# Second stage: transposing the x1 tokens with block transposes on the Vector engine instead of through PSUM on the Tensor engine

A Trainium2 kernel in raw Bass, reviewed for correctness before it was run.

## The reference

~~~python
import numpy as np
import jax
import jax.numpy as jnp
def _softmax(x, axis=-1):
    return jax.nn.softmax(x, axis=axis)
def _gelu(x):
    return jax.nn.gelu(x, approximate=True)
def _silu(x):
    return jax.nn.silu(x)
def _sigmoid(x):
    return jax.nn.sigmoid(x)
def _layernorm(x, axis=-1, eps=1e-05):
    m = jnp.mean(x, axis=axis, keepdims=True)
    v = jnp.var(x, axis=axis, keepdims=True)
    return (x - m) / jnp.sqrt(v + eps)
def _scatter_add(tgt, idx, src, axis=0):
    return tgt.at[idx].add(src)
def _segment_sum(src, seg, n):
    return jax.ops.segment_sum(src, seg, n)
kernel_name = 'mk_seq_postln_d1_jaxref_r4_20a0b9'
def setup_inputs(seed: int=0):
    np.random.seed(seed)
    _w = jnp.asarray
    def _L0_attn_setup():
        import jax, jax.numpy as jnp
        import numpy as np
        HIDDEN = 512
        KEY = 512
        EPS = 1e-05
        key = jax.random.key(seed)
        k1, k2, k3 = jax.random.split(key, 3)
        B, S = (4, 512)
        x = jax.random.normal(k1, (B, S, HIDDEN), dtype=jnp.float32)
        bq = 1.0 / np.sqrt(HIDDEN)
        qkv = jax.random.uniform(k2, (HIDDEN, KEY * 3), minval=-bq, maxval=bq, dtype=jnp.float32)
        bo = 1.0 / np.sqrt(KEY)
        o_proj = jax.random.uniform(k3, (KEY, HIDDEN), minval=-bo, maxval=bo, dtype=jnp.float32)
        gamma = jnp.ones((HIDDEN,), dtype=jnp.float32)
        beta = jnp.zeros((HIDDEN,), dtype=jnp.float32)
        return {'x': x, 'qkv': qkv, 'o_proj': o_proj, 'gamma': gamma, 'beta': beta}
    _L0_attn_in = _L0_attn_setup()
    def _L0_ffn_setup():
        import jax, jax.numpy as jnp
        import numpy as np
        TOP_K = 2
        key = jax.random.key(seed)
        ks = jax.random.split(key, 5)
        B, S, D, INTER, E = (4, 512, 512, 512, 8)
        x = jax.random.normal(ks[0], (B, S, D), dtype=jnp.float32)
        w1 = jax.random.normal(ks[1], (INTER, D), dtype=jnp.float32) * (1.0 / np.sqrt(D))
        w3 = jax.random.normal(ks[2], (INTER, INTER), dtype=jnp.float32) * (1.0 / np.sqrt(INTER))
        w2 = jax.random.normal(ks[3], (D, INTER), dtype=jnp.float32) * (1.0 / np.sqrt(INTER))
        wr = jax.random.normal(ks[4], (E, D), dtype=jnp.float32) * (1.0 / np.sqrt(D))
        return {'x': x, 'w1': w1, 'w3': w3, 'w2': w2, 'wr': wr}
    _L0_ffn_in = _L0_ffn_setup()
    _d = {'L0_attn_x': _L0_attn_in['x'], 'L0_attn_qkv': _L0_attn_in['qkv'], 'L0_attn_o_proj': _L0_attn_in['o_proj'], 'L0_attn_gamma': _L0_attn_in['gamma'], 'L0_attn_beta': _L0_attn_in['beta'], 'L0_ffn_w1': _L0_ffn_in['w1'], 'L0_ffn_w3': _L0_ffn_in['w3'], 'L0_ffn_w2': _L0_ffn_in['w2'], 'L0_ffn_wr': _L0_ffn_in['wr']}
    _x0 = _d['L0_attn_x']
    _d['L0_attn_x'] = jax.random.normal(jax.random.fold_in(jax.random.key(seed), 1), (4, 2048, 512), dtype=_x0.dtype)
    del _x0
    return _d
def reference(L0_attn_x, L0_attn_qkv, L0_attn_o_proj, L0_attn_gamma, L0_attn_beta, L0_ffn_w1, L0_ffn_w3, L0_ffn_w2, L0_ffn_wr):
    def _L0_attn_ref(x, qkv, o_proj, gamma, beta):
        import jax, jax.numpy as jnp
        import numpy as np
        HIDDEN = 512
        KEY = 512
        EPS = 1e-05
        residual = x
        mu = jnp.mean(x, axis=-1, keepdims=True)
        var = jnp.mean((x - mu) ** 2, axis=-1, keepdims=True)
        x_norm = (x - mu) / jnp.sqrt(var + EPS) * gamma + beta
        q = x_norm @ qkv[:, :KEY]
        k = x_norm @ qkv[:, KEY:2 * KEY]
        v = x_norm @ qkv[:, 2 * KEY:]
        scale = 1.0 / jnp.sqrt(jnp.float32(KEY))
        scores = jnp.einsum('bsk,btk->bst', q, k) * scale
        S_len = x.shape[1]
        causal = jnp.tril(jnp.ones((S_len, S_len), dtype=bool))
        scores = jnp.where(causal[None], scores, -jnp.inf)
        attn = jax.nn.softmax(scores, axis=-1)
        out = attn @ v
        out = out @ o_proj
        return out + residual
    def _L0_ffn_ref(x, w1, w3, w2, wr):
        import jax, jax.numpy as jnp
        import numpy as np
        TOP_K = 2
        B, S, D = x.shape
        xr = x.reshape(-1, D)
        route_probs = jax.nn.softmax(xr @ wr.T, axis=-1)
        routes_k, indices_k = jax.lax.top_k(route_probs, TOP_K)
        gates = routes_k / jnp.sum(routes_k, axis=-1, keepdims=True)
        h = jax.nn.silu(xr @ w1.T)
        h = jax.nn.silu(h @ w3.T)
        h = h @ w2.T
        out = jnp.zeros_like(xr)
        for k in range(TOP_K):
            out = out.at[indices_k[:, k]].add(gates[:, k:k + 1] * h)
        return out.reshape(B, S, D)
    x = L0_attn_x
    x = _layernorm(x + _L0_attn_ref(x, L0_attn_qkv, L0_attn_o_proj, L0_attn_gamma, L0_attn_beta), axis=-1)
    x = _layernorm(x + _L0_ffn_ref(x, L0_ffn_w1, L0_ffn_w3, L0_ffn_w2, L0_ffn_wr), axis=-1)
    return x
_drawn_inputs = setup_inputs
def setup_inputs(seed=0):
    import zlib
    import numpy as np
    out = dict(_drawn_inputs(seed))
    spreads = {'L0_attn_gamma': (1.0, 0.6), 'L0_attn_beta': (0.0, 0.504)}
    factors = {'L0_attn_qkv': 3.067, 'L0_attn_o_proj': 2.912, 'L0_ffn_w1': 8.0, 'L0_ffn_wr': 8.0}
    for name, (base, spread) in spreads.items():
        noise = np.random.default_rng([zlib.crc32(name.encode()), seed]).standard_normal(out[name].shape)
        drawn = base * np.exp(spread * noise) if base else spread * noise
        out[name] = jnp.asarray(drawn.astype(out[name].dtype))
    for name, factor in factors.items():
        out[name] = (out[name] * factor).astype(out[name].dtype)
    return out
~~~

## The kernel before

This version passed the check below.

Parts that the change does not touch are left out, as marked.

~~~python
from contextlib import ExitStack
import concourse.bass as bass
from concourse import mybir
from concourse.alu_op_type import AluOpType as ALU
F32 = mybir.dt.float32
F32R = mybir.dt.float32r
BF16 = mybir.dt.bfloat16
U32 = mybir.dt.uint32
ACT = mybir.ActivationFunctionType
AX = mybir.AxisListType
P = 128
D = 512
DC = D // P
EPS = 1e-5
MASKED = -3.0e38
E = 8
TOP_K = 2
DMA = 16
def attention_mlp(nc, x, wq_t, wk_t, wv_t, wo, gamma, beta, w1_t, w3_t, w2_t, wr_t, out):
    B, S = 4, x.shape[0] // 4
    TILES = S // P
    GROUP = 4
    GROUPS = TILES // GROUP
    SCALE = float(D) ** -0.5
# ... lines 25 to 30 left out
    SLOTS = 4
    USES = TILES // SLOTS
    BEFORE = [sum(chunks(u) for u in range(t)) for t in range(TILES + 1)]
    CHUNKS = BEFORE[TILES]
    x1_scratch = nc.dram_tensor("x1_scratch", [B * S, D], F32, kind="Internal").ap()
    with ExitStack() as whole:
        def sb(name, shape, dt=F32, ctx=whole):
            return ctx.enter_context(nc.sbuf_tensor(name, shape, dt))
        def sem(name):
            return whole.enter_context(nc.semaphore(name))
        psum = whole.enter_context(nc.psum_tensor("psum", [P, 8, 512], F32))
# ... lines 42 to 88 left out
        ATTN = 6
        XBANK = 7
# ... lines 91 to 94 left out
        PARTS = (slice(0, 1), slice(1, DC))
# ... lines 96 to 134 left out
        PAIRS = TILES // 2
        FIRST_PAIRS = 3
        PEELED = 2
        XUNITS = 4
        def turn_bank(n):
            return TURN0 + n % 2
        TURNS = []
        for t in range(TILES):
# ... lines 143 to 145 left out
                TURNS += [("v", t + 1 + j) for j in range(GROUP)]
            TURNS += [("p", t, c) for c in range(chunks(t))]
        def turn_use(t, c):
            return TURNS.index(("p", t, c))
        def v_use(tile):
            return TURNS.index(("v", tile))
        NG = B * S // (GROUP * P)
        stage2 = ExitStack()
        whole.enter_context(stage2)
        x1_in = sb("x1_in", [P, 2, GROUP, D], F32, stage2)
        x1t_hi = sb("x1t_hi", [P, DC, GROUP * P], F32R, stage2)
        x1t_lo = sb("x1t_lo", [P, DC, GROUP * P], F32R, stage2)
        h1_hi = sb("h1_hi", [P, DC, GROUP * P], F32R, stage2)
        h1_lo = sb("h1_lo", [P, DC, GROUP * P], F32R, stage2)
        wr_s = sb("wr_s", [P, DC, P], F32R, stage2)
        gates_s = sb("gates_s", [P, GROUP, P], F32R, stage2)
        h2_hi = sb("h2_hi", [P, 2, D], F32R, stage2)
        h2_lo = sb("h2_lo", [P, 2, D], F32R, stage2)
        wr_raw = sb("wr_raw", [P, DC, E], F32, stage2)
        taken = 2 * GROUP * D + 4 * DC * GROUP * P + DC * P + GROUP * P + 4 * D + DC * E
        sb("not_yet_free", [P, 2 * DC * S - taken + (1 + SLOTS) * D + 64], F32, stage2)
        act_f = sb("act_f", [P, 2, D], F32, stage2)
        logits_t = sb("logits_t", [P, GROUP * P], F32, stage2)
        fold_rows = sb("fold_rows", [P, P], F32, stage2)
        expert_f = sb("expert_f", [P, GROUP, E], F32, stage2)
        euler = sb("euler", [P, GROUP, E], F32, stage2)
        logits = sb("logits", [P, GROUP, E], F32, stage2)
        lmax = sb("lmax", [P, GROUP], F32, stage2)
        shifted = sb("shifted", [P, GROUP, E], F32, stage2)
        expo = sb("expo", [P, GROUP, E], F32, stage2)
        esum = sb("esum", [P, GROUP], F32, stage2)
# ... lines 177 to 196 left out
        LOGIT = 4
        LOGIT_T = 5
        ACC = 7
        FINAL = 6
# ... lines 201 to 211 left out
        wr_split = sem("wr_split")
        x1_loaded = [sem(f"x1_loaded{i}") for i in range(2)]
        x1_turned = sem("x1_turned")
        x1t_hi_ready = sem("x1t_hi_ready")
        x1t_ready = sem("x1t_ready")
        h1_product = sem("h1_product")
        h1_hi_ready = sem("h1_hi_ready")
        h1_ready = sem("h1_ready")
        h2_product = sem("h2_product")
        h2_hi_ready = sem("h2_hi_ready")
        h2_ready = sem("h2_ready")
        logits_product = sem("logits_product")
# ... lines 224 to 240 left out
        def fold_bank(n):
            return n if n < 7 else 3
        def h2_bank(n):
            return (n + 2) % 4
        def split_product(pe, bank, ws, w_lo, ms, m_lo_, first, last, n=512):
            o = psum[:, bank, 0:n]
            pe.matmul(o, ws, ms, start=first, stop=False, skip_group_check=True)
            pe.matmul(o, w_lo, ms, start=False, stop=False, skip_group_check=True)
            return pe.matmul(o, ws, m_lo_, start=False, stop=last, skip_group_check=True)
        block = whole.enter_context(nc.Block())
        start_at_one = [*out_stored, out_ready, shift_ready, xt_ready, affine_ready, probs_turned, pv_done, probs_ready, pt_ready,
                        attn_read, h2_ready, h1_hi_ready, h2_hi_ready, logits_copied]
        @block.sync
        def _(sp):
            for s in start_at_one:
                sp.sem_inc(s, 1)
            weights = [w.rearrange("(c p) n -> p c n", p=P) for w in (wq_t, wk_t, wv_t, wo)]
            for pair in range(2):
                for part, c in enumerate(PARTS):
                    for i in (2 * pair, 2 * pair + 1):
                        sp.dma_start(raw[i][:, c, :], weights[i][:, c, :]).then_inc(weights_loaded[i][part], DMA)
                if pair == 0:
                    sp.dma_start(gamma_sb[:], gamma).then_inc(affine_loaded, DMA)
                    sp.dma_start(beta_sb[:], beta).then_inc(affine_loaded, DMA)
            def store_x1(b, t):
                sp.wait_ge(x1_ready, b * TILES + t + 1)
                sp.dma_start(x1_scratch[bass.ds(b * S + t * P, P), :], tok[:, t % SLOTS, :]).then_inc(x1_stored[t % SLOTS], DMA)
            def store_out(b, t):
                sp.wait_ge(out_ready, 1 + b * TILES + t + 1)
                sp.dma_start(out[bass.ds(b * S + t * P, P), :], tok[:, t % SLOTS, :]).then_inc(out_stored[t % SLOTS], DMA)
            def tile(b, t, before=True):
                slot = t % SLOTS
                sp.wait_ge(out_stored[slot], 1 + (b * USES + t // SLOTS) * DMA)
                sp.dma_start(tok[:, slot, :], x[bass.ds(b * S + t * P, P), :]).then_inc(res_loaded[slot], DMA)
                if t >= 2:
                    store_x1(b, t - 2)
# ... lines 277 to 282 left out
            for t in range(3):
                tile(0, t, before=False)
            with sp.Fori(0, B - 1) as b:
                for t in range(3, TILES):
                    tile(b, t)
# ... lines 288 to 294 left out
                store_out(B - 1, t)
            for i in range(SLOTS):
                sp.wait_ge(x1_stored[i], B * USES * DMA)
            sp.wait_ge(pv_done, 1 + B * CHUNKS)
            sp.dma_start(w2_sb[:], w2_t.rearrange("(c p) n -> p c n", p=P)).then_inc(w2_loaded, DMA)
            sp.dma_start(rows[:], x1_scratch[0:E, :]).then_inc(rows_loaded, DMA)
            with sp.Fori(1, NG // 2) as h:
                for s in range(2):
                    sp.wait_ge(x1_turned, (2 * h - 1 + s) * DC)
                    sp.dma_start(x1_in[:, s], x1_scratch[bass.ds((2 * h + s) * 512, 512), :].rearrange("(t p) d -> p t d", p=P)).then_inc(x1_loaded[s], DMA)
            store_out(B - 1, TILES - 1)
            sp.wait_ge(rows_ready, 1)
            for i in range(SLOTS):
                sp.wait_ge(out_stored[i], 1 + B * USES * DMA)
            sp.dma_start(out[0:E, :], rows_out[:]).then_inc(rows_stored, DMA)
            sp.wait_ge(rows_stored, DMA)
        @block.gpsimd
        def _(pool):
            pool.memset(ident[:], 0.0).then_inc(consts_memset, 1)
            pool.memset(ident_bf[:], 0.0).then_inc(consts_memset, 1)
            pool.memset(mask_bf[:], 0.0).then_inc(consts_memset, 1)
            pool.wait_ge(consts_memset, 3)
            for m in (ident, ident_bf):
                pool.affine_select(out=m[:], in_=m[:], compare_op=ALU.not_equal, fill=1.0, base=0,
                                   pattern=[[-1, P]], channel_multiplier=1).then_inc(consts_ready, 1)
# ... lines 320 to 337 left out
            def norm_behind(b, t, a=0, z=2):
# ... lines 339 to 342 left out
                scale_and_shift(a, z, rstd_ready, n * 3, shift_ready)
            def tile(b, t, last=False, before=True):
                g, k = t // GROUP, t % GROUP
                pool.wait_ge(res_loaded[t % SLOTS], (b * USES + t // SLOTS + 1) * DMA)
# ... lines 347 to 370 left out
            for t in range(PEELED):
                tile(0, t, before=False)
            with pool.Fori(0, B - 1) as b:
                batch(b, False)
            batch(B - 1, True)
            pool.wait_ge(scores_ready, B * CHUNKS)
            for buffer in (wr_s, gates_s, h2_hi, h2_lo):
# ... lines 378 to 386 left out
            pool.iota(expert_f[:], pattern=[[0, GROUP], [1, E]], base=0, channel_multiplier=0,
                      allow_small_or_imprecise_dtypes=True).then_inc(iota_ready, 1)
            pool.memset(euler[:], 2.718281828459045).then_inc(euler_ready, 1)
            pool.wait_ge(euler_ready, 1)
# ... lines 391 to 401 left out
        def _(act):
            def weights_to_hi(pair, chunks_=range(DC)):
                for c in chunks_:
                    for i in (2 * pair, 2 * pair + 1):
                        act.wait_ge(weights_loaded[i][min(c, 1)], DMA)
                        act.activation(raw_hi[i][:, c, :], raw[i][:, c, :], ACT.Copy).then_inc(weights_hi, 1)
            def fold_to_hi(pair):
                for n in range(pair * DC, (pair + 1) * DC):
                    act.wait_ge(fold_done, n + 1)
                    act.activation((m_hi, wvo_hi)[pair][:, n % DC, :], psum[:, fold_bank(n), :], ACT.Copy).then_inc(fold_hi, 1)
            def load_x(b, pair):
                for slot in range(2):
                    act.dma_start(xin[:, slot, :], x[bass.ds(b * S + (2 * pair + slot) * P, P), :]).then_inc(x_loaded[slot], DMA)
            def turn_x(b, g, u, more=True):
                n = g * XUNITS + u
                act.wait_ge(xt_ready, 1 + b * (GROUPS * XUNITS) + n)
# ... lines 418 to 428 left out
            def project_g(b, g):
                for j in range(DC):
                    act.wait_ge(g_projected, b * (GROUPS * DC) + g * DC + j + 1)
                    act.activation(g_hi[:, j, :], psum[:, j, :], ACT.Copy).then_inc(g_hi_ready, 1)
            def normalise(slot, o, y):
                return act.activation(o, y, ACT.Identity, bias=shift[:, slot:slot + 1], scale=rstd[:, slot:slot + 1])
            def norm_x(b, pair):
# ... lines 436 to 438 left out
            def norm_behind(b, t, slots=(0, 1)):
# ... lines 440 to 443 left out
                if 1 in slots:
                    slot = (t - 1) % SLOTS
                    act.wait_ge(x1_stored[slot], (b * USES + (t - 1) // SLOTS + 1) * DMA)
                    y = tok[:, slot, :]
                    normalise(1, y, y).then_inc(out_ready, 1)
            def project_v(b, tile):
                act.wait_ge(v_projected, b * TILES + tile + 1)
                act.activation(v_hi[:, tile, :], psum[:, turn_bank(v_use(tile)), :], ACT.Copy).then_inc(v_hi_ready, 1)
            def exp(b, t, c):
                if c == 0:
# ... lines 454 to 466 left out
            def turn_probs(b, t, c):
# ... lines 468 to 470 left out
                w = width(t, c)
                act.activation(pt_hi[:, n % 2, 0:w], psum[:, turn_bank(turn_use(t, c)), 0:w], ACT.Copy).then_inc(pt_hi_ready, 1)
            def load_w13(j):
                for n in (j, j + 1):
                    w = (w1_t, w3_t)[n // DC]
                    act.dma_start(xin[:, n % 2, :], w[n % DC * P:(n % DC + 1) * P, :]).then_inc(w13_loaded[n % 2], DMA)
            def split_w13(j):
                for n in (j, j + 1):
                    act.wait_ge(w13_loaded[n % 2], (n // 2 + 1) * DMA)
                    act.activation((w1_hi, w3_hi)[n // DC][:, n % DC, :], xin[:, n % 2, :], ACT.Copy).then_inc(w13_hi, 1)
            def tile(b, t, last=False, before=True):
                g, k = t // GROUP, t % GROUP
# ... lines 483 to 538 left out
                if last and from_tile - 1 <= t < TILES - 2:
                    if t >= from_tile:
                        act.wait_ge(w13_split, 2 * (t - from_tile) + 2)
                    load_w13(2 * (t - from_tile) + 2)
                if last and t == TILES - 2:
                    act.wait_ge(scores_ready, B * CHUNKS)
                    for i in range(SLOTS):
                        act.wait_ge(x1_stored[i], 2 * GROUP // SLOTS * DMA)
                    for i in range(2):
                        act.dma_start(x1_in[:, i], x1_scratch[i * 512:(i + 1) * 512, :].rearrange("(t p) d -> p t d", p=P)).then_inc(x1_loaded[i], DMA)
                    act.dma_start(wr_raw[:], wr_t.rearrange("(c p) n -> p c n", p=P)).then_inc(wr_loaded, DMA)
            def batch(b, last):
                for t in range(PEELED, TILES):
                    tile(b, t, last)
                if not last:
                    for t in range(PEELED):
                        tile(b + 1, t)
            load_x(0, 0)
            weights_to_hi(0, range(1))
# ... lines 558 to 571 left out
            project_g(0, 0)
            exp(0, 0, 0)
            norm_x(0, 2)
            project_v(0, 0)
            for t in range(PEELED):
                tile(0, t, before=False)
            with act.Fori(0, B - 1) as b:
                batch(b, False)
            batch(B - 1, True)
            def turn_x1(i, c):
                act.wait_ge(x1_turned, i * DC + c + 1)
                act.activation(x1t_hi[:, c, :], psum[:, c, :], ACT.Copy).then_inc(x1t_hi_ready, 1)
            def silu(bank, n, hi, done):
                act.activation(act_f[:, n % 2, :], psum[:, bank, :], ACT.Silu)
                act.activation(hi, psum[:, bank, :], ACT.Silu).then_inc(done, 1)
            def group(i, last):
                for n in range(DC):
                    act.wait_ge(h1_product, i * 4 + n + 1)
                    if n < 2:
                        act.wait_ge(h2_ready, 1 + i * 4)
                    else:
                        act.wait_ge(h1_ready, i * 4 + n - 1)
                    silu(n, n, h1_hi[:, n, :], h1_hi_ready)
                if not last:
                    turn_x1(i + 1, 0)
                    turn_x1(i + 1, 1)
                for n in range(GROUP):
                    if n == 3 and not last:
                        turn_x1(i + 1, 2)
                        turn_x1(i + 1, 3)
                    act.wait_ge(h2_product, i * 4 + n + 1)
                    if n < 2:
                        act.wait_ge(h1_ready, i * 4 + 3 + n)
                    else:
                        act.wait_ge(h2_ready, 1 + i * 4 + n - 1)
                        act.wait_ge(gated, i * 4 + n)
                    silu(h2_bank(n), n, h2_hi[:, n % 2, :], h2_hi_ready)
            for c in range(DC):
                turn_x1(0, c)
            norm_behind(B - 1, TILES - 1)
            with act.Fori(0, NG - 1) as i:
                group(i, False)
            norm_behind(B, 0, (1,))
            group(NG - 1, True)
            act.wait_ge(acc_done, 1)
            act.activation(acc_sb[:], psum[:, ACC, :], ACT.Copy).then_inc(acc_copied, 1)
            for c in range(DC):
                act.wait_ge(acc_turned, c + 1)
                act.activation(acc_t[:, c, :], psum[:, c, 0:P], ACT.Copy).then_inc(acc_t_ready, 1)
        @block.vector
        def _(dve):
            def carry_wait():
                dve.memset(unused[:], 0.0)
            def weights_to_lo(pair, chunks_=range(DC)):
                for c in chunks_:
                    for k in range(2):
                        i = 2 * pair + k
                        dve.wait_ge(weights_hi, pair * 2 * DC + 2 * c + k + 1)
                        dve.tensor_tensor(raw_lo[i][:, c, :], raw[i][:, c, :], raw_hi[i][:, c, :], ALU.subtract).then_inc(weights_split, 1)
            def fold_to_lo(pair):
                hi, lo = ((m_hi, m_lo), (wvo_hi, wvo_lo))[pair]
                for n in range(pair * DC, (pair + 1) * DC):
                    dve.wait_ge(fold_hi, n + 1)
                    dve.tensor_tensor(lo[:, n % DC, :], psum[:, fold_bank(n), :], hi[:, n % DC, :], ALU.subtract).then_inc(fold_split, 1)
            FIRST_OWN = FIRST_PAIRS + 1 + 8
            OWN = PAIRS + TILES + TILES * 3 + (TILES - GROUP)
            count, last_own = [0], [0]
            at_batch = [0]
            def mine(instruction):
                instruction.then_inc(own, 1)
                count[0] += 1
                dve.wait_ge(own, at_batch[0] * OWN + count[0])
            def statistics(rows_of, a, z, requested):
                for s in range(a, z):
                    done = dve.bn_stats(stats[:, s, :], rows_of(s))
                mine(done)
                carry_wait()
# ... lines 649 to 655 left out
            def split_x(b, g, u):
# ... lines 657 to 663 left out
                dve.tensor_tensor(xt_lo[:, c:c + 2, at:at + 256], value, xt_hi[:, c:c + 2, at:at + 256],
                                  ALU.subtract).then_inc(xt_ready, 1)
            def split_g(b, g):
                for j in range(DC):
                    dve.wait_ge(g_hi_ready, b * (GROUPS * DC) + g * DC + j + 1)
                    dve.tensor_tensor(g_lo[:, j, :], psum[:, j, :], g_hi[:, j, :], ALU.subtract).then_inc(g_ready, 1)
            def split_v(b, tile):
                dve.wait_ge(v_hi_ready, b * TILES + tile + 1)
                dve.tensor_tensor(v_lo[:, tile, :], psum[:, turn_bank(v_use(tile)), :], v_hi[:, tile, :],
                                  ALU.subtract).then_inc(v_ready, 1)
            def split_probs(b, t, c):
                n, w = BEFORE[t] + c, width(t, c)
                dve.wait_ge(pt_hi_ready, b * CHUNKS + n + 1)
                dve.tensor_tensor(pt_lo[:, n % 2, 0:w], psum[:, turn_bank(turn_use(t, c)), 0:w],
                                  pt_hi[:, n % 2, 0:w], ALU.subtract).then_inc(pt_ready, 1)
            def chunk_max(b, t, c):
                dve.wait_ge(scores_ready, b * CHUNKS + BEFORE[t] + c + 1)
                return dve.tensor_reduce((rowmax if chunks(t) == 1 else rowmax4)[:, c:c + 1], psum[:, c, 0:width(t, c)], AX.X, ALU.max)
            def row_bias(b, t):
                mine(chunk_max(b, t, chunks(t) - 1))
# ... lines 684 to 703 left out
            def split_w13(j):
                for n in (j, j + 1):
                    dve.wait_ge(w13_hi, n + 1)
                    dve.tensor_tensor((w1_lo, w3_lo)[n // DC][:, n % DC, :], xin[:, n % 2, :], (w1_hi, w3_hi)[n // DC][:, n % DC, :],
                                      ALU.subtract).then_inc(w13_split, 1)
            def tile(b, t, last=False, before=True):
                g, k = t // GROUP, t % GROUP
                more = g + 1 < GROUPS
# ... lines 712 to 764 left out
                from_tile = TILES - 1 - GROUP
                if last and from_tile <= t < TILES - 1:
                    split_w13(2 * (t - from_tile))
            def batch(b, last):
                at_batch[0] = b
                count[0] = FIRST_OWN
                for t in range(PEELED, TILES):
                    tile(b, t, last)
                if last:
                    residual(b, TILES - 1)
                    split_first_x1()
                    norm_behind(b, TILES - 1)
                    last_own[0] = count[0]
                else:
                    row_bias(b + 1, 0)
                    norm_x(b + 1, 2)
                    residual(b, TILES - 1)
                    split_v(b + 1, 0)
                    for t in range(PEELED):
                        tile(b + 1, t)
                    assert count[0] == FIRST_OWN + OWN
            def split_wr():
                dve.wait_ge(zeros_ready, 4)
                dve.wait_ge(wr_loaded, DMA)
                dve.tensor_copy(wr_s[:, :, 0:E], wr_raw[:]).then_inc(wr_hi, 1)
                dve.wait_ge(wr_hi, 1)
                dve.tensor_tensor(wr_s[:, :, E:2 * E], wr_raw[:], wr_s[:, :, 0:E], ALU.subtract).then_inc(wr_split, 1)
            def split_first_x1():
                for c in range(DC):
                    dve.wait_ge(x1t_hi_ready, c + 1)
                    dve.tensor_tensor(x1t_lo[:, c, :], psum[:, c, :], x1t_hi[:, c, :], ALU.subtract).then_inc(x1t_ready, 1)
            norm_x(0, 0)
            weights_to_lo(0, range(2))
            split_x(0, 0, 0)
            weights_to_lo(0, range(2, 3))
            split_x(0, 0, 1)
            weights_to_lo(0, range(3, DC))
            norm_x(0, 1)
            weights_to_lo(1, range(2))
            fold_to_lo(0)
# ... lines 805 to 811 left out
            split_v(0, 0)
            for t in range(PEELED):
                tile(0, t, before=False)
            assert count[0] == FIRST_OWN
            with dve.Fori(0, B - 1) as b:
                batch(b, False)
            batch(B - 1, True)
            dve.wait_ge(iota_ready, 1)
            ROUTE = 15
            def group(i, last):
                count = [0]
                def mine(instruction):
                    instruction.then_inc(rown, 1)
                    count[0] += 1
                    dve.wait_ge(rown, i * ROUTE + count[0])
                def spread(a):
                    return a.unsqueeze(2).to_broadcast([P, GROUP, E])
                def split_x1(c):
                    dve.wait_ge(x1t_hi_ready, (i + 1) * DC + c + 1)
                    dve.tensor_tensor(x1t_lo[:, c, :], psum[:, c, :], x1t_hi[:, c, :], ALU.subtract).then_inc(x1t_ready, 1)
                def split_h2(n):
                    dve.wait_ge(h2_hi_ready, 1 + i * 4 + n + 1)
                    dve.tensor_tensor(h2_lo[:, n % 2, :], act_f[:, n % 2, :], h2_hi[:, n % 2, :], ALU.subtract).then_inc(h2_ready, 1)
                def split_h1(n):
                    dve.wait_ge(h1_hi_ready, 1 + i * 4 + n + 1)
                    dve.tensor_tensor(h1_lo[:, n, :], act_f[:, n % 2, :], h1_hi[:, n, :], ALU.subtract).then_inc(h1_ready, 1)
                dve.wait_ge(logits_product, i + 1)
                dve.tensor_copy(logits_t[:], psum[:, LOGIT, :]).then_inc(logits_copied, 1)
                split_h1(0)
# ... lines 841 to 844 left out
                mine(dve.tensor_reduce(lmax[:], logits[:], AX.X, ALU.max))
                dve.tensor_tensor(shifted[:], logits[:], spread(lmax[:]), ALU.subtract).then_inc(logits_shifted, 1)
                split_h1(1)
                split_h1(2)
# ... lines 849 to 867 left out
                mine(dve.tensor_reduce(ksum[:], kept[:], AX.X, ALU.add))
                mine(dve.reciprocal(krec[:], ksum[:]))
                dve.wait_ge(gated, i * 4 + 1)
                mine(dve.tensor_tensor(gate_f[:], kept[:], spread(krec[:]), ALU.mult))
                assert count[0] == ROUTE, count[0]
                dve.tensor_copy(gates_s[:, :, 0:E], gate_f[:]).then_inc(gates_ready, 1)
                dve.wait_ge(gates_ready, 2 * i + 1)
                dve.tensor_tensor(gates_s[:, :, E:2 * E], gate_f[:], gates_s[:, :, 0:E], ALU.subtract).then_inc(gates_ready, 1)
                if not last:
                    split_x1(0)
                    split_x1(1)
                for n in range(GROUP):
                    if n == 3 and not last:
                        split_x1(2)
                        split_x1(3)
                    split_h2(n)
            with dve.Fori(0, NG - 1) as i:
                group(i, False)
            at_batch[0], count[0] = B - 1, last_own[0]
            norm_behind(B, 0, 1, 2)
            group(NG - 1, True)
            dve.wait_ge(rows_loaded, DMA)
            dve.wait_ge(rows_product, 1)
            done = NG * ROUTE
            dve.tensor_tensor(rows[:], rows[:], psum[0:E, FINAL, :], ALU.add).then_inc(rown, 1)
            dve.wait_ge(rown, done + 1)
            dve.bn_stats(rstats[:], rows[:]).then_inc(rown, 1)
            dve.wait_ge(rown, done + 2)
            dve.bn_aggr(rmeanvar[:], rstats[:]).then_inc(rown, 1)
            dve.wait_ge(rown, done + 3)
            dve.tensor_scalar(rvar_eps[:], rmeanvar[:, 1:2], EPS, None, ALU.add).then_inc(rows_variance, 1)
            dve.wait_ge(rows_rstd, 1)
            dve.tensor_scalar(rows_out[:], rows[:], rmeanvar[:, 0:1], rrstd[:], ALU.subtract, ALU.mult).then_inc(rows_ready, 1)
        @block.tensor
        def _(pe):
# ... lines 903 to 914 left out
            def turn_x(b, g, u):
# ... lines 916 to 919 left out
                for k in range(2):
                    c = 2 * (u % 2) + k
                    for tile in range(2):
                        at = 256 * k + P * tile
                        last = pe.transpose(psum[:, XBANK, at:at + P], xin[:, tile, c * P:(c + 1) * P], ident[:])
                last.then_inc(x_turned, 1)
            def project_g(b, g, first=False):
                pe.wait_ge(probs_ready, 1 + b * CHUNKS + BEFORE[GROUP * g])
                at = slice(GROUP * g * P, GROUP * (g + 1) * P)
# ... lines 929 to 955 left out
            def score(b, t, c):
# ... lines 957 to 960 left out
                for k in range(DC):
# ... lines 962 to 965 left out
                    if k == 0 and c == chunks(t) - 1:
                        pe.matmul(psum[:, c, w - P:w], ident_bf[:], mask_bf[:], start=False, stop=False, skip_group_check=True)
                last.then_inc(scores_ready, 1)
            def turn_probs(b, t, c):
# ... lines 970 to 972 left out
                for k in range(width(t, c) // P):
                    last = pe.transpose(psum[:, turn_bank(n), k * P:(k + 1) * P],
                                        probs[:, key_start(t, c) + k * P:key_start(t, c) + (k + 1) * P], ident[:])
                last.then_inc(probs_turned, 1)
            def attend(b, t, c):
# ... lines 978 to 989 left out
                last.then_inc(pv_done, 1)
            def tile(b, t, last=False, before=True):
                g, k = t // GROUP, t % GROUP
                more = g + 1 < GROUPS
# ... lines 994 to 1045 left out
            fold_weights(1, range(1, DC))
            project_g(0, 0, first=True)
            score(0, 0, 0)
            project_v(0, 0)
            for t in range(PEELED):
                tile(0, t, before=False)
            with pe.Fori(0, B - 1) as b:
                batch(b, False)
            batch(B - 1, True)
            def turn_x1(slot, c):
                for t in range(GROUP):
                    last = pe.transpose(psum[:, c, t * P:(t + 1) * P], x1_in[:, slot, t, c * P:(c + 1) * P], ident[:])
                last.then_inc(x1_turned, 1)
            def gate(i, n, before=False):
                if n == 0:
                    pe.wait_ge(gates_ready, 2 * i + 2)
                pe.wait_ge(h2_ready, 1 + i * 4 + (0 if before else n + 1))
                pe.matmul(psum[:, ACC, :], gates_s[:, n, :], h2_hi[:, n % 2, :], start=False, stop=False, skip_group_check=True)
                pe.matmul(psum[:, ACC, :], gates_s[:, n, :], h2_lo[:, n % 2, :], start=False, stop=False, skip_group_check=True).then_inc(gated, 1)
            def group(i, last_group, parity):
                pe.wait_ge(logits_copied, 1 + i)
                for c in range(DC):
                    pe.wait_ge(x1t_ready, i * DC + c + 1)
                    pe.matmul(psum[:, LOGIT, :], wr_s[:, c, :], x1t_hi[:, c, :], start=(c == 0), stop=False)
                    last = pe.matmul(psum[:, LOGIT, :], wr_s[:, c, :], x1t_lo[:, c, :], start=False, stop=(c == DC - 1))
                last.then_inc(logits_product, 1)
                for n in range(DC):
                    if n < 2:
                        pe.wait_ge(h2_hi_ready, 1 + i * 4 - 1 + n)
                    cols = slice(n * P, (n + 1) * P)
                    for c in range(DC):
                        last = split_product(pe, n, w1_hi[:, c, cols], w1_lo[:, c, cols], x1t_hi[:, c, :], x1t_lo[:, c, :], c == 0, c == DC - 1)
                    last.then_inc(h1_product, 1)
                    if n == 0:
                        gate(i, 3, before=True)
                        pe.wait_ge(logits_copied, 1 + i + 1)
                        for t in range(GROUP):
                            last = pe.transpose(psum[:, LOGIT_T, t * P:(t + 1) * P], logits_t[:, t * P:(t + 1) * P], ident[:])
                        last.then_inc(logits_turned, 1)
                if not last_group:
                    pe.wait_ge(x1_loaded[1 - parity], loads(parity))
                    for c in range(2):
                        pe.wait_ge(h1_hi_ready, 1 + i * 4 + c + 1)
                        turn_x1(1 - parity, c)
                for n in range(GROUP):
                    if n == 0:
                        pe.wait_ge(h1_hi_ready, 1 + i * 4 + 3)
                    if n == 2 and not last_group:
                        pe.wait_ge(x1t_ready, (i + 1) * DC + 2)
                    at = slice(n * P, (n + 1) * P)
                    for c in range(DC):
                        if n == 0:
                            pe.wait_ge(h1_ready, i * 4 + c + 1)
                        if n >= 2 and c == 1:
                            gate(i, n - 2)
                        last = split_product(pe, h2_bank(n), h1_hi[:, c, at], h1_lo[:, c, at], w3_hi[:, c, :], w3_lo[:, c, :], c == 0, c == DC - 1)
                    last.then_inc(h2_product, 1)
                    if n == 2 and not last_group:
                        for c in (2, 3):
                            pe.wait_ge(h2_hi_ready, 1 + i * 4 + c - 1)
                            turn_x1(1 - parity, c)
                gate(i, 2)
            pe.wait_ge(x1_loaded[0], DMA)
            pe.wait_ge(probs_ready, 1 + B * CHUNKS)
            for c in range(DC):
                turn_x1(0, c)
            pe.wait_ge(zeros_ready, 4)
            pe.matmul(psum[:, ACC, :], gates_s[:, 0, :], h2_hi[:, 0, :], start=True, stop=False, skip_group_check=True)
            pe.wait_ge(fold_ready, 1)
            pe.wait_ge(wr_split, 1)
            pe.wait_ge(w13_split, 2 * DC)
            with pe.Fori(0, NG // 2 - 1) as h:
                for parity in range(2):
                    def loads(parity_):
                        return h * DMA + (1 + parity_) * DMA
                    group(2 * h + parity, False, parity)
            def loads(parity_):
                return (NG // 2) * DMA
            group(NG - 2, False, 0)
            group(NG - 1, True, 1)
            gate(NG - 1, 3)
            pe.drain().then_inc(acc_done, 1)
            pe.wait_ge(acc_copied, 1)
            pe.wait_ge(h2_hi_ready, 1 + NG * 4)
            for c in range(DC):
                pe.matmul(psum[:, c, 0:P], acc_sb[:, c * P:(c + 1) * P], fold_rows[:], start=True, stop=True).then_inc(acc_turned, 1)
            pe.wait_ge(w2_loaded, DMA)
            for c in range(DC):
                pe.wait_ge(acc_t_ready, c + 1)
                last = pe.matmul(psum[:, FINAL, :], acc_t[:, c, :], w2_sb[:, c, :], start=(c == 0), stop=(c == DC - 1))
            last.then_inc(rows_product, 1)
def kernel(L0_attn_x, L0_attn_qkv, L0_attn_o_proj, L0_attn_gamma, L0_attn_beta, L0_ffn_w1, L0_ffn_w3, L0_ffn_w2, L0_ffn_wr):
    import numpy as np
    import concourse.bacc as bacc
    from concourse.bass_utils import run_bass_kernel_spmd
    x = np.asarray(L0_attn_x)
# ... lines 1142 to 1155 left out
    arrays = {f"in_{k}": np.ascontiguousarray(a) for k, a in arrays.items()}
    nc = bacc.Bacc("TRN2", target_bir_lowering=False, num_devices=1)
    args = [nc.dram_tensor(k, a.shape, mybir.dt.from_np(a.dtype), kind="ExternalInput").ap() for k, a in arrays.items()]
    out = nc.dram_tensor("out_dram", arrays["in_x"].shape, F32, kind="ExternalOutput").ap()
    attention_mlp(nc, *args, out)
    r = run_bass_kernel_spmd(nc, [arrays], core_ids=[0])
    return r.results[0]["out_dram"].reshape(x.shape)
~~~

## The change

The MLP stage needs each group of 512 x1 rows with features on the partitions. The change takes that transpose off the Tensor engine. Four DMAs per group place 32x32 blocks so that the Vector engine's block transpose yields the full transpose in a new SBUF buffer, `x1t_f`. The Scalar engine then rounds `x1t_f` to `x1t_hi`, and the Vector engine subtracts to get `x1t_lo`. `h1_hi` and `h1_lo` move behind the pad so that `x1t_f` fits in the space freed early, and PSUM banks 0 to 3 serve only the products.

~~~diff
--- before.py
+++ after.py
@@ -151,20 +151,21 @@
             return TURNS.index(("v", tile))
         NG = B * S // (GROUP * P)
         stage2 = ExitStack()
         whole.enter_context(stage2)
-        x1_in = sb("x1_in", [P, 2, GROUP, D], F32, stage2)
+        x1_in = sb("x1_in", [P, 2, DC, GROUP * P], F32, stage2)
         x1t_hi = sb("x1t_hi", [P, DC, GROUP * P], F32R, stage2)
         x1t_lo = sb("x1t_lo", [P, DC, GROUP * P], F32R, stage2)
-        h1_hi = sb("h1_hi", [P, DC, GROUP * P], F32R, stage2)
-        h1_lo = sb("h1_lo", [P, DC, GROUP * P], F32R, stage2)
+        x1t_f = sb("x1t_f", [P, DC, GROUP * P], F32, stage2)
         wr_s = sb("wr_s", [P, DC, P], F32R, stage2)
         gates_s = sb("gates_s", [P, GROUP, P], F32R, stage2)
         h2_hi = sb("h2_hi", [P, 2, D], F32R, stage2)
         h2_lo = sb("h2_lo", [P, 2, D], F32R, stage2)
         wr_raw = sb("wr_raw", [P, DC, E], F32, stage2)
-        taken = 2 * GROUP * D + 4 * DC * GROUP * P + DC * P + GROUP * P + 4 * D + DC * E
+        taken = 2 * GROUP * D + 3 * DC * GROUP * P + DC * P + GROUP * P + 4 * D + DC * E
         sb("not_yet_free", [P, 2 * DC * S - taken + (1 + SLOTS) * D + 64], F32, stage2)
+        h1_hi = sb("h1_hi", [P, DC, GROUP * P], F32R, stage2)
+        h1_lo = sb("h1_lo", [P, DC, GROUP * P], F32R, stage2)
         act_f = sb("act_f", [P, 2, D], F32, stage2)
         logits_t = sb("logits_t", [P, GROUP * P], F32, stage2)
         fold_rows = sb("fold_rows", [P, P], F32, stage2)
         expert_f = sb("expert_f", [P, GROUP, E], F32, stage2)
@@ -246,8 +247,15 @@
             o = psum[:, bank, 0:n]
             pe.matmul(o, ws, ms, start=first, stop=False, skip_group_check=True)
             pe.matmul(o, w_lo, ms, start=False, stop=False, skip_group_check=True)
             return pe.matmul(o, ws, m_lo_, start=False, stop=last, skip_group_check=True)
+        QUADRANTS, LANES = 4, 32
+        LOADS = QUADRANTS * DMA
+        def load_x1(engine, slot, first_row):
+            rows_of = x1_scratch[bass.ds(first_row, GROUP * P), :].rearrange("(t j) (c q i) -> q j c t i", j=LANES, q=QUADRANTS, i=LANES)
+            for q in range(QUADRANTS):
+                engine.dma_start(x1_in[q * LANES:(q + 1) * LANES, slot].rearrange("j c (t i) -> j c t i", i=LANES),
+                                 rows_of[q]).then_inc(x1_loaded[slot], DMA)
         block = whole.enter_context(nc.Block())
         start_at_one = [*out_stored, out_ready, shift_ready, xt_ready, affine_ready, probs_turned, pv_done, probs_ready, pt_ready,
                         attn_read, h2_ready, h1_hi_ready, h2_hi_ready, logits_copied]
         @block.sync
@@ -300,9 +308,9 @@
             sp.dma_start(rows[:], x1_scratch[0:E, :]).then_inc(rows_loaded, DMA)
             with sp.Fori(1, NG // 2) as h:
                 for s in range(2):
                     sp.wait_ge(x1_turned, (2 * h - 1 + s) * DC)
-                    sp.dma_start(x1_in[:, s], x1_scratch[bass.ds((2 * h + s) * 512, 512), :].rearrange("(t p) d -> p t d", p=P)).then_inc(x1_loaded[s], DMA)
+                    load_x1(sp, s, (2 * h + s) * (GROUP * P))
             store_out(B - 1, TILES - 1)
             sp.wait_ge(rows_ready, 1)
             for i in range(SLOTS):
                 sp.wait_ge(out_stored[i], 1 + B * USES * DMA)
@@ -544,9 +552,9 @@
                     act.wait_ge(scores_ready, B * CHUNKS)
                     for i in range(SLOTS):
                         act.wait_ge(x1_stored[i], 2 * GROUP // SLOTS * DMA)
                     for i in range(2):
-                        act.dma_start(x1_in[:, i], x1_scratch[i * 512:(i + 1) * 512, :].rearrange("(t p) d -> p t d", p=P)).then_inc(x1_loaded[i], DMA)
+                        load_x1(act, i, i * GROUP * P)
                     act.dma_start(wr_raw[:], wr_t.rearrange("(c p) n -> p c n", p=P)).then_inc(wr_loaded, DMA)
             def batch(b, last):
                 for t in range(PEELED, TILES):
                     tile(b, t, last)
@@ -577,11 +585,11 @@
                 tile(0, t, before=False)
             with act.Fori(0, B - 1) as b:
                 batch(b, False)
             batch(B - 1, True)
-            def turn_x1(i, c):
+            def round_x1(i, c):
                 act.wait_ge(x1_turned, i * DC + c + 1)
-                act.activation(x1t_hi[:, c, :], psum[:, c, :], ACT.Copy).then_inc(x1t_hi_ready, 1)
+                act.activation(x1t_hi[:, c, :], x1t_f[:, c, :], ACT.Copy).then_inc(x1t_hi_ready, 1)
             def silu(bank, n, hi, done):
                 act.activation(act_f[:, n % 2, :], psum[:, bank, :], ACT.Silu)
                 act.activation(hi, psum[:, bank, :], ACT.Silu).then_inc(done, 1)
             def group(i, last):
@@ -592,23 +600,23 @@
                     else:
                         act.wait_ge(h1_ready, i * 4 + n - 1)
                     silu(n, n, h1_hi[:, n, :], h1_hi_ready)
                 if not last:
-                    turn_x1(i + 1, 0)
-                    turn_x1(i + 1, 1)
+                    round_x1(i + 1, 0)
+                    round_x1(i + 1, 1)
                 for n in range(GROUP):
                     if n == 3 and not last:
-                        turn_x1(i + 1, 2)
-                        turn_x1(i + 1, 3)
+                        round_x1(i + 1, 2)
+                        round_x1(i + 1, 3)
                     act.wait_ge(h2_product, i * 4 + n + 1)
                     if n < 2:
                         act.wait_ge(h1_ready, i * 4 + 3 + n)
                     else:
                         act.wait_ge(h2_ready, 1 + i * 4 + n - 1)
                         act.wait_ge(gated, i * 4 + n)
                     silu(h2_bank(n), n, h2_hi[:, n % 2, :], h2_hi_ready)
             for c in range(DC):
-                turn_x1(0, c)
+                round_x1(0, c)
             norm_behind(B - 1, TILES - 1)
             with act.Fori(0, NG - 1) as i:
                 group(i, False)
             norm_behind(B, 0, (1,))
@@ -770,10 +778,10 @@
                 count[0] = FIRST_OWN
                 for t in range(PEELED, TILES):
                     tile(b, t, last)
                 if last:
+                    split_first_x1()
                     residual(b, TILES - 1)
-                    split_first_x1()
                     norm_behind(b, TILES - 1)
                     last_own[0] = count[0]
                 else:
                     row_bias(b + 1, 0)
@@ -788,12 +796,17 @@
                 dve.wait_ge(wr_loaded, DMA)
                 dve.tensor_copy(wr_s[:, :, 0:E], wr_raw[:]).then_inc(wr_hi, 1)
                 dve.wait_ge(wr_hi, 1)
                 dve.tensor_tensor(wr_s[:, :, E:2 * E], wr_raw[:], wr_s[:, :, 0:E], ALU.subtract).then_inc(wr_split, 1)
+            def turn_x1(slot, c):
+                dve.transpose(x1t_f[:, c, :], x1_in[:, slot, c, :]).then_inc(x1_turned, 1)
             def split_first_x1():
+                dve.wait_ge(x1_loaded[0], LOADS)
+                for c in range(DC):
+                    turn_x1(0, c)
                 for c in range(DC):
                     dve.wait_ge(x1t_hi_ready, c + 1)
-                    dve.tensor_tensor(x1t_lo[:, c, :], psum[:, c, :], x1t_hi[:, c, :], ALU.subtract).then_inc(x1t_ready, 1)
+                    dve.tensor_tensor(x1t_lo[:, c, :], x1t_f[:, c, :], x1t_hi[:, c, :], ALU.subtract).then_inc(x1t_ready, 1)
             norm_x(0, 0)
             weights_to_lo(0, range(2))
             split_x(0, 0, 0)
             weights_to_lo(0, range(2, 3))
@@ -817,9 +830,9 @@
                 batch(b, False)
             batch(B - 1, True)
             dve.wait_ge(iota_ready, 1)
             ROUTE = 15
-            def group(i, last):
+            def group(i, last, parity, loads):
                 count = [0]
                 def mine(instruction):
                     instruction.then_inc(rown, 1)
                     count[0] += 1
@@ -827,9 +840,9 @@
                 def spread(a):
                     return a.unsqueeze(2).to_broadcast([P, GROUP, E])
                 def split_x1(c):
                     dve.wait_ge(x1t_hi_ready, (i + 1) * DC + c + 1)
-                    dve.tensor_tensor(x1t_lo[:, c, :], psum[:, c, :], x1t_hi[:, c, :], ALU.subtract).then_inc(x1t_ready, 1)
+                    dve.tensor_tensor(x1t_lo[:, c, :], x1t_f[:, c, :], x1t_hi[:, c, :], ALU.subtract).then_inc(x1t_ready, 1)
                 def split_h2(n):
                     dve.wait_ge(h2_hi_ready, 1 + i * 4 + n + 1)
                     dve.tensor_tensor(h2_lo[:, n % 2, :], act_f[:, n % 2, :], h2_hi[:, n % 2, :], ALU.subtract).then_inc(h2_ready, 1)
                 def split_h1(n):
@@ -873,20 +886,26 @@
                 dve.tensor_copy(gates_s[:, :, 0:E], gate_f[:]).then_inc(gates_ready, 1)
                 dve.wait_ge(gates_ready, 2 * i + 1)
                 dve.tensor_tensor(gates_s[:, :, E:2 * E], gate_f[:], gates_s[:, :, 0:E], ALU.subtract).then_inc(gates_ready, 1)
                 if not last:
+                    dve.wait_ge(x1_loaded[1 - parity], loads)
+                    dve.wait_ge(x1t_ready, i * DC + DC)
+                    for c in range(DC):
+                        turn_x1(1 - parity, c)
                     split_x1(0)
                     split_x1(1)
                 for n in range(GROUP):
                     if n == 3 and not last:
                         split_x1(2)
                         split_x1(3)
                     split_h2(n)
-            with dve.Fori(0, NG - 1) as i:
-                group(i, False)
+            with dve.Fori(0, NG // 2 - 1) as h:
+                group(2 * h, False, 0, h * LOADS + LOADS)
+                group(2 * h + 1, False, 1, h * LOADS + 2 * LOADS)
+            group(NG - 2, False, 0, NG // 2 * LOADS)
             at_batch[0], count[0] = B - 1, last_own[0]
             norm_behind(B, 0, 1, 2)
-            group(NG - 1, True)
+            group(NG - 1, True, 1, 0)
             dve.wait_ge(rows_loaded, DMA)
             dve.wait_ge(rows_product, 1)
             done = NG * ROUTE
             dve.tensor_tensor(rows[:], rows[:], psum[0:E, FINAL, :], ALU.add).then_inc(rown, 1)
@@ -1051,19 +1070,15 @@
                 tile(0, t, before=False)
             with pe.Fori(0, B - 1) as b:
                 batch(b, False)
             batch(B - 1, True)
-            def turn_x1(slot, c):
-                for t in range(GROUP):
-                    last = pe.transpose(psum[:, c, t * P:(t + 1) * P], x1_in[:, slot, t, c * P:(c + 1) * P], ident[:])
-                last.then_inc(x1_turned, 1)
             def gate(i, n, before=False):
                 if n == 0:
                     pe.wait_ge(gates_ready, 2 * i + 2)
                 pe.wait_ge(h2_ready, 1 + i * 4 + (0 if before else n + 1))
                 pe.matmul(psum[:, ACC, :], gates_s[:, n, :], h2_hi[:, n % 2, :], start=False, stop=False, skip_group_check=True)
                 pe.matmul(psum[:, ACC, :], gates_s[:, n, :], h2_lo[:, n % 2, :], start=False, stop=False, skip_group_check=True).then_inc(gated, 1)
-            def group(i, last_group, parity):
+            def group(i):
                 pe.wait_ge(logits_copied, 1 + i)
                 for c in range(DC):
                     pe.wait_ge(x1t_ready, i * DC + c + 1)
                     pe.matmul(psum[:, LOGIT, :], wr_s[:, c, :], x1t_hi[:, c, :], start=(c == 0), stop=False)
@@ -1081,49 +1096,31 @@
                         pe.wait_ge(logits_copied, 1 + i + 1)
                         for t in range(GROUP):
                             last = pe.transpose(psum[:, LOGIT_T, t * P:(t + 1) * P], logits_t[:, t * P:(t + 1) * P], ident[:])
                         last.then_inc(logits_turned, 1)
-                if not last_group:
-                    pe.wait_ge(x1_loaded[1 - parity], loads(parity))
-                    for c in range(2):
-                        pe.wait_ge(h1_hi_ready, 1 + i * 4 + c + 1)
-                        turn_x1(1 - parity, c)
                 for n in range(GROUP):
                     if n == 0:
                         pe.wait_ge(h1_hi_ready, 1 + i * 4 + 3)
-                    if n == 2 and not last_group:
-                        pe.wait_ge(x1t_ready, (i + 1) * DC + 2)
                     at = slice(n * P, (n + 1) * P)
                     for c in range(DC):
                         if n == 0:
                             pe.wait_ge(h1_ready, i * 4 + c + 1)
                         if n >= 2 and c == 1:
                             gate(i, n - 2)
                         last = split_product(pe, h2_bank(n), h1_hi[:, c, at], h1_lo[:, c, at], w3_hi[:, c, :], w3_lo[:, c, :], c == 0, c == DC - 1)
                     last.then_inc(h2_product, 1)
-                    if n == 2 and not last_group:
-                        for c in (2, 3):
-                            pe.wait_ge(h2_hi_ready, 1 + i * 4 + c - 1)
-                            turn_x1(1 - parity, c)
                 gate(i, 2)
-            pe.wait_ge(x1_loaded[0], DMA)
             pe.wait_ge(probs_ready, 1 + B * CHUNKS)
-            for c in range(DC):
-                turn_x1(0, c)
             pe.wait_ge(zeros_ready, 4)
             pe.matmul(psum[:, ACC, :], gates_s[:, 0, :], h2_hi[:, 0, :], start=True, stop=False, skip_group_check=True)
             pe.wait_ge(fold_ready, 1)
             pe.wait_ge(wr_split, 1)
             pe.wait_ge(w13_split, 2 * DC)
             with pe.Fori(0, NG // 2 - 1) as h:
                 for parity in range(2):
-                    def loads(parity_):
-                        return h * DMA + (1 + parity_) * DMA
-                    group(2 * h + parity, False, parity)
-            def loads(parity_):
-                return (NG // 2) * DMA
-            group(NG - 2, False, 0)
-            group(NG - 1, True, 1)
+                    group(2 * h + parity)
+            group(NG - 2)
+            group(NG - 1)
             gate(NG - 1, 3)
             pe.drain().then_inc(acc_done, 1)
             pe.wait_ge(acc_copied, 1)
             pe.wait_ge(h2_hi_ready, 1 + NG * 4)
~~~

## The check

The check is the build for the chip, then a run in the instruction-level simulator with its race detector on. The run must end, and the outputs must be finite and agree with the reference within bounds. The ways it can end:

A. it passes
B. a data race: two accesses to the same memory (SBUF, PSUM or DRAM) that nothing orders, a PSUM bank conflict among them
C. a semaphore race: a wait that different increments can meet, or an increment or clear that is not ordered with a wait and can change what the wait sees
D. deadlock or hang: instructions wait on each other for ever, whether the build finds the cycle, the simulator stops, or the run times out
E. NaN or inf turns up in an output or on the way
F. wrong values: finite, but they differ from the reference by more than the check allows
G. a read of memory that was never written or still holds another tile's data, or an access out of bounds
H. the build refuses the kernel: no space, an operand or instruction that the hardware rules do not allow, or a check of the builder such as low-precision accumulation
I. the chip stops the program with an error

## The review, before the run

**Layout.** `load_x1` sets `x1_in[32q+j, slot, c, 32t+i] = x1[32t+j, 128c+32q+i]`. The Trainium skill's page "VectorE: DVE Perf Modes" says the Vector transpose works on independent 32x32 blocks. Hence `x1t_f[32q+i, c, 32t+j]` holds row 32t+j, feature 128c+32q+i, which is the old `x1t` layout. Four quadrants of 32 lanes, 4 chunks and 16 blocks of 32 fill every byte of the slot.

**Load counts.** Each load adds 4 × 16 = 64 = `LOADS`.
- Group 2h waits for slot 1 at 64(h+1). Group 2h+1 waits for slot 0 at 64(h+2). Group 14 waits for slot 1 at 512, its eighth load.
- The Vector loop covers groups 0..13, then 14, `norm_behind` and 15, the same order as before.
- A slot's next load waits for `x1_turned` at `(2 * h - 1 + s) * DC`, which is exactly the turn of its previous occupant. Only one load per semaphore is in flight, so no partial sum can satisfy a wait.

**`x1t_f`, one buffer.** The Vector engine writes it. The Scalar engine reads it after `x1_turned`, and the Vector subtract reads it after `x1t_hi_ready`. The next write follows `dve.wait_ge(x1t_ready, i * DC + DC)`, so all four earlier subtracts are complete. Each of those waited on the Scalar read.

**`x1t_hi`, `x1t_lo` against Tensor reads.** `x1_turned` no longer comes from the Tensor engine. The Scalar engine still passes `h1_product` at 4i+4 before `round_x1(i + 1, 0)`. The `x1t_lo` write follows through `x1t_hi_ready`. Ordered.

**PSUM banks 0..3.**
- h1 n=0 and n=1 wait for `h2_hi_ready` at 4i and 4i+1. These are the reads of the previous h2 n=2 (bank 0) and n=3 (bank 1). The second also covers banks 2 and 3.
- h2 n=0 (bank 2) waits for `h1_hi_ready` at 4i+4, and bank 3 is covered by `h1_ready` at 4i+4.
- For the first group, `probs_ready` at `1 + B * CHUNKS` remains. No Vector read of these banks is left in the loop.

**Cycles.** The Vector turns come after `gates_ready`, which needs `gated` at 4i+1. The Tensor engine supplies that inside h1 n=0, from the previous group's h2. The Scalar engine's first two rounds wait only on these turns. `split_h2(0)` then needs h2 n=0, which needs only h1 splits already done. No cycle.

**Reorder of `split_first_x1`.** It now waits for the Scalar engine to finish the last batch before `residual(b, TILES - 1)` runs. The last residual needs that batch's probabilities, while the Scalar `norm_behind(B - 1, TILES - 1)` comes after `round_x1(0, c)`. Nothing shown waits the other way. The residual reads bank 6, which stage two first writes at the end.

**Space.** `x1_in` to `wr_raw` take 13344 words, inside the 16384 words spanned by `2 * DC * S`. The pad still ends at 19008 words. `h1_hi` and `h1_lo` are first written after `h1_product`, as `act_f` was at the same starting address. The buffers behind them move by 4096 words onto stage-one memory whose list is not shown. Fixed inputs such as `w2_sb` still wait for `pv_done`. The pool's hidden wait before `fold_rows` cannot be checked.

**Numerics.** The same fp32 values are rounded and subtracted; only the source moves from PSUM to SBUF.

**Least trust.** The four-dimensional copy in `load_x1` comes first. On the DRAM side j and c merge (4 × 128 = 512), leaving three dimensions. The SBUF side splits at 32 partitions, so a builder that balances both sides may need four. The shifted tail buffers come second.

A 72%, B 8%, C 1%, D 4%, E 1%, F 2%, G 2%, H 9%, I 1%

Forecast: A

## The result

The version passed the check. It also gave the right result on a Trainium2 chip.

## Why

The version passed the build, the simulator with its race detector, and a run on the chip. No version with a part left out was run, so each slip named below is reasoning from the code and is marked not run.

**Layout.** `load_x1` puts row 32t+j, feature 128c+32q+i at partition 32q+j, chunk c, column 32t+i. `dve.transpose(x1t_f[:, c, :], x1_in[:, slot, c, :])` swaps i and j inside each 32x32 block and leaves q and t in place. The Trainium skill's page "VectorE: DVE Perf Modes" states that the Vector transpose covers 32x32 blocks only, so the DMA has to place the blocks. The result is the layout that the Tensor transposes gave. With the old row-per-partition load, features would have stayed in the wrong blocks and the values would have been wrong (not run).

**Four DMAs on one semaphore.** Each load adds 4 × 16 = 64, which is `LOADS`.
- In the Vector loop h runs 0 to 6. Group 2h waits for slot 1 at 64(h+1), and group 2h+1 waits for slot 0 at 64(h+2). Group 14 waits for slot 1 at 512.
- Each slot is loaded once by the Scalar queue and seven times by `sp.Fori(1, NG // 2)`, which makes 8 × 64 = 512.
- The reload waits on `sp.wait_ge(x1_turned, (2 * h - 1 + s) * DC)`. At h=1 this is 4 for slot 0 and 8 for slot 1, the turns of groups 0 and 1. Only one load per semaphore is therefore in flight.
- Had the old `DMA` step of 16 stayed in the waits, increments from any of the four transfers could have met them before the slot was full (not run).

**One `x1t_f` for every group.** The Scalar engine reads chunk c after `act.wait_ge(x1_turned, i * DC + c + 1)`. The Vector subtract follows `x1t_hi_ready`. The next turns come after `dve.wait_ge(x1t_ready, i * DC + DC)`, which covers all four earlier subtracts and, through them, the Scalar reads. For group 0 the value is 4, which `split_first_x1` supplies.

**First use of `x1t_f`.** It lies in memory that stage one used. The Vector engine turns only after `dve.wait_ge(x1_loaded[0], LOADS)`. Those DMAs were issued after `act.wait_ge(scores_ready, B * CHUNKS)`, that is after the last scores. Moving `h1_hi` and `h1_lo` behind the pad makes room for it in that early space: `x1_in` to `x1t_f` end at word 10240 and `wr_raw` ends at 13344 of the 16384 in `2 * DC * S`, where keeping both in front would have taken 17440.

**`x1t_hi` and `x1t_lo` against Tensor reads.** `x1_turned` now comes from the Vector engine. The order holds because `round_x1(i + 1, 0)` follows the loop that waits for `h1_product` up to 4i+4. `x1t_lo` follows through `x1t_hi_ready`. Rounding before that loop would have been a deadlock (not run): the Vector turns come after `split_h1(3)`, which needs the last `h1_hi_ready` of that loop.

**PSUM banks 0 to 3.** With no transposes there, the removed waits had guarded only their write and read. The products keep their own waits: `h2_hi_ready` at 4i and 4i+1 before h1, and `h1_hi_ready` at 4i+4 and `h1_ready` before h2.

**The moved `residual`.** `x1t_ready` at 1 to 4 no longer implies that the last residual has run. Tensor work of group 0 uses banks 4, 5, 7 and 0 to 3. `ATTN = 6` is reused only as `FINAL = 6` at the end. The Scalar engine also rounds first and runs `norm_behind` second, the same order as the Vector engine, so the two do not block each other.

The body of `residual`, the Pool waits before `fold_rows` and the stage-one buffers that the stage-two ones overlay are left out. That they are safe rests on the pass, not on a printed line.

## On a chip

`split_x1` now has two SBUF inputs where one was in PSUM, and the Trainium skill's page "VectorE: DVE Perf Modes" describes a hang that such an instruction can cause together with a later Vector instruction when its two inputs start in different quadrants. The code shows both `x1t_f` and `x1t_hi` starting at partition 0, and the chip run gave the right result. Speed is open: the 32-element runs of `load_x1` are 128 bytes, below the 512 bytes that "DMA: Bandwidth & Descriptors" gives for line rate, and no timing is shown.

## The review in hindsight

The forecast of A was right. The deciding steps were the load counts ("Only one load per semaphore is in flight, so no partial sum can satisfy a wait") and the order that replaces the Tensor engine's own program order ("The Scalar engine still passes `h1_product` at 4i+4 before `round_x1(i + 1, 0)`").

The place of least trust, the four-dimensional copy in `load_x1`, was accepted by the build. The review left that as a builder question because no printed line states the builder's limit.

One real gap: the "Space" paragraph shows that `x1t_f` fits in the early space, but does not say what orders its first write after stage one. The printed chain is `scores_ready` at `B * CHUNKS`, then the Scalar DMAs, then `dve.wait_ge(x1_loaded[0], LOADS)`. For the moved `residual` the review checked the PSUM bank and the cycle, but did not state that `x1t_ready` had stopped implying the residual.

## What to carry to other kernels

When a step moves from one engine to another, list every order that the old engine's program order gave for free, and find the semaphore that gives each one now. Here `h1_product` protects `x1t_hi` once the Tensor engine no longer signals `x1_turned`. When one DMA becomes several on one semaphore, recompute every wait to the full sum and check that the next load cannot start before the previous one is consumed. A 32x32 block transpose over all 128 partitions leaves each block in its quadrant, so for a full transpose another step (here the load) has to place the blocks across the quadrants; follow one element by its indices through both steps.
